# Attention stage: separate self and cross loads of K and Q with their own semaphores, and a re-timed order of row-maximum tiles and shift steps

A Trainium2 kernel in raw Bass, reviewed for correctness before it was run.

## The reference

~~~python
import numpy as np
import jax
import jax.numpy as jnp
def _softmax(x, axis=-1):
    return jax.nn.softmax(x, axis=axis)
def _gelu(x):
    return jax.nn.gelu(x, approximate=True)
def _silu(x):
    return jax.nn.silu(x)
def _sigmoid(x):
    return jax.nn.sigmoid(x)
def _layernorm(x, axis=-1, eps=1e-05):
    m = jnp.mean(x, axis=axis, keepdims=True)
    v = jnp.var(x, axis=axis, keepdims=True)
    return (x - m) / jnp.sqrt(v + eps)
def _scatter_add(tgt, idx, src, axis=0):
    return tgt.at[idx].add(src)
def _segment_sum(src, seg, n):
    return jax.ops.segment_sum(src, seg, n)
kernel_name = 'mk_flamingo_gated_d1_seqx_r4_e72141'
def setup_inputs(seed: int=0):
    np.random.seed(seed)
    _w = jnp.asarray
    def _rec_inputs():
        import jax
        import jax.numpy as jnp
        _rk = jax.random.key(seed)
        x = -0.0002928 + 1 * jax.random.normal(jax.random.fold_in(_rk, 1), (8, 512, 256), jnp.float32)
        _lenS = 512 - jax.random.randint(jax.random.fold_in(_rk, 7), (8,), 0, max(1, 512 // 4) + 1, jnp.int32)
        _lenS2 = 1601 - jax.random.randint(jax.random.fold_in(_rk, 8), (8,), 0, max(1, 1601 // 4) + 1, jnp.int32)
        _ctx_512P = jax.random.normal(jax.random.fold_in(_rk, 11), (8, 16, 128), jnp.float32)
        _ctx_512c = jax.random.dirichlet(jax.random.fold_in(_rk, 511), 0.3 * jnp.ones((16,), jnp.float32), (8, 1601))
        _ctx_512t = jnp.einsum('bsk,bkd->bsd', _ctx_512c, _ctx_512P)
        _ctx_512t = _ctx_512t * jax.lax.rsqrt(jnp.mean(jnp.square(_ctx_512t)) + 1e-12) * 0.953939
        ctx_512 = 0.00222621 + 0.99962 * (_ctx_512t + 0.3 * jax.random.normal(jax.random.fold_in(_rk, 611), (8, 1601, 128), jnp.float32))
        _g = jax.random.normal(jax.random.fold_in(_rk, 9001), (2, 1), jnp.float32)
        _g = jnp.sign(_g) * jnp.maximum(jnp.abs(_g), 1.0) + (_g == 0) * 1.0
        g_xattn = _g[0]
        g_ffn = _g[1]
        return (x, ctx_512, g_xattn, g_ffn)
    x, ctx_512, g_xattn, g_ffn = _rec_inputs()
    def _L0_xattn_setup():
        import jax, jax.numpy as jnp
        import numpy as np
        B, T, TC, C, CC, H = (2, 512, 128, 256, 128, 16)
        D = C // H
        def _heads(t):
            b, l, _ = t.shape
            return t.reshape(b, l, H, D).transpose(0, 2, 1, 3)
        key = jax.random.key(seed)
        ks = jax.random.split(key, 18)
        w = lambda k, i, o: jax.random.normal(k, (i, o), jnp.float32) / np.sqrt(i).astype(np.float32)
        return {'x': jax.random.normal(ks[0], (B, T, C), jnp.float32), 'cross_input': jax.random.normal(ks[1], (B, TC, CC), jnp.float32), 'Wk': w(ks[2], C, C), 'bk': jnp.zeros((C,), jnp.float32), 'Wq': w(ks[3], C, C), 'bq': jnp.zeros((C,), jnp.float32), 'Wv': w(ks[4], C, C), 'bv': jnp.zeros((C,), jnp.float32), 'Wck': w(ks[5], CC, C), 'bck': jnp.zeros((C,), jnp.float32), 'Wcq': w(ks[6], C, C), 'bcq': jnp.zeros((C,), jnp.float32), 'Wcv': w(ks[7], CC, C), 'bcv': jnp.zeros((C,), jnp.float32), 'Wp': w(ks[8], C, C), 'bp': jnp.zeros((C,), jnp.float32)}
    _L0_xattn_all = _L0_xattn_setup()
    _L0_xattn_in = {k: v for k, v in _L0_xattn_all.items() if k in ('Wk', 'bk', 'Wq', 'bq', 'Wv', 'bv', 'Wck', 'bck', 'Wcq', 'bcq', 'Wcv', 'bcv', 'Wp', 'bp')}
    del _L0_xattn_all
    def _L0_ffn_setup():
        import jax, jax.numpy as jnp
        import numpy as np
        H, I, E, NS, C = (256, 256, 6, 2, 2)
        TOPK = 2
        TEMP = 1.0
        EPS = 1e-06
        key = jax.random.key(seed)
        ks = jax.random.split(key, 20)
        sd = 0.02
        inp = {'x': jax.random.normal(ks[0], (4, 512, H), jnp.float32), 'router_W': jax.random.normal(ks[1], (C, H, E), jnp.float32) * sd, 'router_b': jax.random.normal(ks[2], (C, E), jnp.float32) * sd, 'gate_bias': jax.random.normal(ks[3], (C, E), jnp.float32) * sd, 'exp_Wup': jax.random.normal(ks[4], (E, H, I), jnp.float32) * sd, 'exp_bup': jnp.zeros((E, I), jnp.float32), 'exp_Wg': jax.random.normal(ks[5], (E, I, I), jnp.float32) * sd, 'exp_bg': jnp.zeros((E, I), jnp.float32), 'exp_Wdown': jax.random.normal(ks[6], (E, I, H), jnp.float32) * sd, 'exp_bdown': jnp.zeros((E, H), jnp.float32), 'share_Wup': jax.random.normal(ks[7], (H, NS * I), jnp.float32) * sd, 'share_bup': jnp.zeros((NS * I,), jnp.float32), 'share_Wg': jax.random.normal(ks[8], (I, I), jnp.float32) * sd, 'share_bg': jnp.zeros((I,), jnp.float32), 'share_Wdown': jax.random.normal(ks[9], (I, H), jnp.float32) * sd, 'share_bdown': jnp.zeros((H,), jnp.float32), 'norm_w': jnp.ones((C, H), jnp.float32)}
        return inp
    _L0_ffn_all = _L0_ffn_setup()
    _L0_ffn_in = {k: v for k, v in _L0_ffn_all.items() if k in ('router_W', 'router_b', 'gate_bias', 'exp_Wup', 'exp_bup', 'exp_Wg', 'exp_bg', 'exp_Wdown', 'exp_bdown', 'share_Wup', 'share_bup', 'share_Wg', 'share_bg', 'share_Wdown', 'share_bdown', 'norm_w')}
    del _L0_ffn_all
    return {'x': x, 'ctx_512': ctx_512, 'g_xattn': g_xattn, 'g_ffn': g_ffn, 'L0_xattn_Wk': _L0_xattn_in['Wk'], 'L0_xattn_bk': _L0_xattn_in['bk'], 'L0_xattn_Wq': _L0_xattn_in['Wq'], 'L0_xattn_bq': _L0_xattn_in['bq'], 'L0_xattn_Wv': _L0_xattn_in['Wv'], 'L0_xattn_bv': _L0_xattn_in['bv'], 'L0_xattn_Wck': _L0_xattn_in['Wck'], 'L0_xattn_bck': _L0_xattn_in['bck'], 'L0_xattn_Wcq': _L0_xattn_in['Wcq'], 'L0_xattn_bcq': _L0_xattn_in['bcq'], 'L0_xattn_Wcv': _L0_xattn_in['Wcv'], 'L0_xattn_bcv': _L0_xattn_in['bcv'], 'L0_xattn_Wp': _L0_xattn_in['Wp'], 'L0_xattn_bp': _L0_xattn_in['bp'], 'L0_ffn_router_W': _L0_ffn_in['router_W'], 'L0_ffn_router_b': _L0_ffn_in['router_b'], 'L0_ffn_gate_bias': _L0_ffn_in['gate_bias'], 'L0_ffn_exp_Wup': _L0_ffn_in['exp_Wup'], 'L0_ffn_exp_bup': _L0_ffn_in['exp_bup'], 'L0_ffn_exp_Wg': _L0_ffn_in['exp_Wg'], 'L0_ffn_exp_bg': _L0_ffn_in['exp_bg'], 'L0_ffn_exp_Wdown': _L0_ffn_in['exp_Wdown'], 'L0_ffn_exp_bdown': _L0_ffn_in['exp_bdown'], 'L0_ffn_share_Wup': _L0_ffn_in['share_Wup'], 'L0_ffn_share_bup': _L0_ffn_in['share_bup'], 'L0_ffn_share_Wg': _L0_ffn_in['share_Wg'], 'L0_ffn_share_bg': _L0_ffn_in['share_bg'], 'L0_ffn_share_Wdown': _L0_ffn_in['share_Wdown'], 'L0_ffn_share_bdown': _L0_ffn_in['share_bdown'], 'L0_ffn_norm_w': _L0_ffn_in['norm_w']}
def reference(x, ctx_512, g_xattn, g_ffn, L0_xattn_Wk, L0_xattn_bk, L0_xattn_Wq, L0_xattn_bq, L0_xattn_Wv, L0_xattn_bv, L0_xattn_Wck, L0_xattn_bck, L0_xattn_Wcq, L0_xattn_bcq, L0_xattn_Wcv, L0_xattn_bcv, L0_xattn_Wp, L0_xattn_bp, L0_ffn_router_W, L0_ffn_router_b, L0_ffn_gate_bias, L0_ffn_exp_Wup, L0_ffn_exp_bup, L0_ffn_exp_Wg, L0_ffn_exp_bg, L0_ffn_exp_Wdown, L0_ffn_exp_bdown, L0_ffn_share_Wup, L0_ffn_share_bup, L0_ffn_share_Wg, L0_ffn_share_bg, L0_ffn_share_Wdown, L0_ffn_share_bdown, L0_ffn_norm_w):
    import jax
    import jax.numpy as jnp
    def _L0_xattn_ref(x, cross_input, Wk, bk, Wq, bq, Wv, bv, Wck, bck, Wcq, bcq, Wcv, bcv, Wp, bp):
        import jax, jax.numpy as jnp
        import numpy as np
        B, T, TC, C, CC, H = (2, 512, 128, 256, 128, 16)
        D = C // H
        def _heads(t):
            b, l, _ = t.shape
            return t.reshape(b, l, H, D).transpose(0, 2, 1, 3)
        scale = np.float32(1.0 / np.sqrt(D))
        q = _heads(x @ Wq + bq)
        k = _heads(x @ Wk + bk)
        v = _heads(x @ Wv + bv)
        att = jnp.einsum('bhqd,bhkd->bhqk', q, k) * scale
        causal = jnp.tril(jnp.ones((T, T), bool))
        att = jnp.where(causal[None, None], att, -jnp.inf)
        y = jnp.einsum('bhqk,bhkd->bhqd', jax.nn.softmax(att, axis=-1), v)
        qc = _heads(x @ Wcq + bcq)
        kc = _heads(cross_input @ Wck + bck)
        vc = _heads(cross_input @ Wcv + bcv)
        attc = jnp.einsum('bhqd,bhkd->bhqk', qc, kc) * scale
        y = y + jnp.einsum('bhqk,bhkd->bhqd', jax.nn.softmax(attc, axis=-1), vc)
        y = y.transpose(0, 2, 1, 3).reshape(x.shape[0], T, C)
        return y @ Wp + bp
    def _L0_ffn_ref(x, router_W, router_b, gate_bias, exp_Wup, exp_bup, exp_Wg, exp_bg, exp_Wdown, exp_bdown, share_Wup, share_bup, share_Wg, share_bg, share_Wdown, share_bdown, norm_w):
        import jax, jax.numpy as jnp
        import numpy as np
        H, I, E, NS, C = (256, 256, 6, 2, 2)
        TOPK = 2
        TEMP = 1.0
        EPS = 1e-06
        B, S, Hd = x.shape
        xf = x.reshape(-1, Hd)
        for j in range(C):
            residual = xf
            gate = (xf @ router_W[j] + router_b[j]) / TEMP
            biased = gate + gate_bias[j]
            _, ids = jax.lax.top_k(biased, TOPK)
            sel = (ids[:, :, None] == jnp.arange(E)[None, None, :]).any(axis=1)
            weights = jax.nn.softmax(jnp.where(sel, gate, -jnp.inf), axis=-1)
            h = jnp.einsum('nh,ehi->eni', xf, exp_Wup) + exp_bup[:, None, :]
            h = jax.nn.silu(jnp.einsum('eni,eij->enj', h, exp_Wg) + exp_bg[:, None, :]) * h
            eo = jnp.einsum('eni,eih->enh', h, exp_Wdown) + exp_bdown[:, None, :]
            combined = jnp.einsum('ne,enh->nh', weights, eo)
            s = (xf @ share_Wup + share_bup).reshape(-1, NS, I)
            s = jax.nn.silu(s @ share_Wg + share_bg) * s
            share_out = (s @ share_Wdown + share_bdown).sum(axis=1)
            z = combined + share_out
            y = residual + z
            y = y * jax.lax.rsqrt(jnp.mean(y * y, axis=-1, keepdims=True) + EPS) * norm_w[j]
            xf = y
        return xf.reshape(B, S, Hd)
    x = x + jnp.tanh(g_xattn[0]) * _L0_xattn_ref(_layernorm(x, axis=-1), ctx_512, L0_xattn_Wk, L0_xattn_bk, L0_xattn_Wq, L0_xattn_bq, L0_xattn_Wv, L0_xattn_bv, L0_xattn_Wck, L0_xattn_bck, L0_xattn_Wcq, L0_xattn_bcq, L0_xattn_Wcv, L0_xattn_bcv, L0_xattn_Wp, L0_xattn_bp)
    x = x + jnp.tanh(g_ffn[0]) * _L0_ffn_ref(_layernorm(x, axis=-1), L0_ffn_router_W, L0_ffn_router_b, L0_ffn_gate_bias, L0_ffn_exp_Wup, L0_ffn_exp_bup, L0_ffn_exp_Wg, L0_ffn_exp_bg, L0_ffn_exp_Wdown, L0_ffn_exp_bdown, L0_ffn_share_Wup, L0_ffn_share_bup, L0_ffn_share_Wg, L0_ffn_share_bg, L0_ffn_share_Wdown, L0_ffn_share_bdown, L0_ffn_norm_w)
    return x
_drawn_inputs = setup_inputs
def setup_inputs(seed=0):
    import zlib
    import numpy as np
    out = dict(_drawn_inputs(seed))
    spreads = {'L0_xattn_bk': (0.0, 0.8),
     'L0_xattn_bq': (0.0, 0.453),
     'L0_xattn_bv': (0.0, 0.1),
     'L0_xattn_bck': (0.0, 0.8),
     'L0_xattn_bcq': (0.0, 0.334),
     'L0_xattn_bcv': (0.0, 0.1),
     'L0_xattn_bp': (0.0, 0.1),
     'L0_ffn_exp_bup': (0.0, 0.8),
     'L0_ffn_exp_bg': (0.0, 0.602),
     'L0_ffn_exp_bdown': (0.0, 0.1),
     'L0_ffn_share_bup': (0.0, 0.506),
     'L0_ffn_share_bg': (0.0, 0.289),
     'L0_ffn_share_bdown': (0.0, 0.1),
     'L0_ffn_norm_w': (1.0, 0.2)}
    factors = {'L0_ffn_exp_Wup': 3.325, 'L0_ffn_exp_Wg': 4.328, 'L0_ffn_exp_Wdown': 3.128}
    for name, (base, spread) in spreads.items():
        noise = np.random.default_rng([zlib.crc32(name.encode()), seed]).standard_normal(out[name].shape)
        drawn = base * np.exp(spread * noise) if base else spread * noise
        out[name] = jnp.asarray(drawn.astype(out[name].dtype))
    for name, factor in factors.items():
        out[name] = (out[name] * factor).astype(out[name].dtype)
    return out
~~~

## The kernel before

This version passed the check below.

Parts that the change does not touch are left out, as marked.

~~~python
from contextlib import ExitStack
import numpy as np
import concourse.bass as bass
import concourse.mybir as mybir
from concourse.alu_op_type import AluOpType as ALU
ACT = mybir.ActivationFunctionType
AX = mybir.AxisListType
F32, F32R, BF16 = mybir.dt.float32, mybir.dt.float32r, mybir.dt.bfloat16
P = 128
B, T, C = 8, 512, 256
H, D = 16, 16
TC, CC = 1601, 128
KC = C // P
QT = T // P
G = 4
NG = H // G
NI = B * NG
GC = G * D
NK = T + TC
CTXT = -(-TC // P)
NKT = QT + CTXT
LASTK = TC - (CTXT - 1) * P
TCE = TC + TC % 2
SCALE = 1.0 / float(np.sqrt(D))
NEG = -3.0e38
NE, NS, NL, IW = 6, 2, 2, 256
NX = NE + NS
LN_EPS, RMS_EPS = 1e-5, 1e-6
QPART = [0, 1, 2, 0, 1, 0]
KPART = [0, 0, 0, 1, 1, 2]
KROWS = D * len(QPART)
SROWS = KROWS + 3
# ... lines 33 to 36 left out
class Res:
    def __init__(self, nc, ctx, prefix):
        self.nc, self.ctx, self.prefix, self.spare, self.sems = nc, ctx, prefix, {}, []
    def sb(self, name, shape, dt=F32):
        return self.ctx.enter_context(self.nc.sbuf_tensor(self.prefix + name, shape, dt))
    def ps(self, name, shape, dt=F32):
        return self.ctx.enter_context(self.nc.psum_tensor(self.prefix + name, shape, dt))
    def sem(self, name):
        s = self.ctx.enter_context(self.nc.semaphore(self.prefix + name))
        self.sems.append(s)
        return s
    def prime(self, credit=()):
        extra = dict(credit)
        with self.nc.Block() as block:
            @block.gpsimd
            def _(pool):
                for s in self.sems:
                    pool.sem_inc(s, 1 + extra.get(s.name, 0))
    def carrier(self, eng):
        if id(eng) not in self.spare:
            self.spare[id(eng)] = self.sem(f"spare{len(self.spare)}")
        eng.sem_inc(self.spare[id(eng)], 1)
def wait(eng, sem, count):
    eng.wait_ge(sem, count + 1)
def mm3(pe, out, wH, wL, xH, xL, start, stop):
    pe.matmul(out, wL, xH, start=start, stop=False)
    pe.matmul(out, wH, xL, start=False, stop=False)
    return pe.matmul(out, wH, xH, start=False, stop=stop)
def stage_project(nc, a, QS, KS, VS, idf):
    with ExitStack() as ctx:
# ... lines 67 to 82 left out
        NR = 7
        rem = r_.sb("rem", [P, NR, T])
        NBANK = 6
# ... lines 86 to 94 left out
        CH = [402, 400, 400, 400]
        outs = [("q", 0, 0, "q0"), ("q", 1, 0, "q0"), ("q", 0, 1, "q1"), ("q", 1, 1, "q1"),
                ("k", 2, 0, "k0"), ("k", 2, 1, "k1"), ("vs", 0), ("vs", 2)]
        NSELF = len(outs)
# ... lines 99 to 104 left out
        NO = len(outs)
        split = [k for k, o in enumerate(outs) if o[0] in "qkc"]
        rank = {k: j for j, k in enumerate(split)}
        NSP = len(split)
# ... lines 109 to 119 left out
        with nc.Block() as block:
            @block.sync
            def _(sp):
# ... lines 123 to 140 left out
                def body(b, more):
                    if more:
                        wait(sp, s_xn, QT * (b + 1))
                        sp.dma_start(xin[:, :, :], a["x"][bass.ds(b + 1, 1)].rearrange("o (t p) c -> p (o t) c", p=P)).then_inc(s_x, 16)
                        wait(sp, s_ctxL, b + 1)
                        wait(sp, s_ctxH, b + 1)
                        sp.dma_start(ctxr[:, 0:TC], a["ctxT"][bass.ds(b + 1, 1)].rearrange("o c t -> (o c) t")).then_inc(s_c, 16)
                    for tag in ("q0", "q1", "k0", "k1", "c0", "c1"):
                        write(b, tag)
# ... lines 150 to 251 left out
            def _(act):
# ... lines 253 to 257 left out
                def x_high(n):
                    wait(act, s_out, NO * n if isinstance(n, int) and n == 0 else NO * (n - 1) + NSELF)
                    for c in range(KC):
                        wait(act, s_T, KC * n + c + 1)
# ... lines 262 to 301 left out
            def _(pe):
# ... lines 303 to 309 left out
                def body(b, more):
                    for k, o in enumerate(outs):
# ... lines 312 to 320 left out
                        if o[0] in "qk":
                            w, cg = o[1], o[2]
                            for c in range(KC):
                                cols = slice(cg * P, (cg + 1) * P)
                                ins = mm3(pe, bank[:, :], wH[:, w, c, cols], wL[:, w, c, cols], xH[:, c, :], xL[:, c, :],
                                          c == 0, c == KC - 1)
                        elif o[0] == "vs":
                            for i in range(2):
                                tok = slice((o[1] + i) * P, (o[1] + i + 1) * P)
                                for c in range(KC):
                                    ins = mm3(pe, bank[:, i * C:(i + 1) * C], xH[:, c, tok], xL[:, c, tok],
                                              wH[:, 3, c, :], wL[:, 3, c, :], c == 0, c == KC - 1)
                        elif o[0] == "c":
                            cols = slice(o[2] * P, (o[2] + 1) * P)
                            at, n = o[1], o[4]
                            ins = mm3(pe, bank[:, 0:n], cH[:, 0, cols], cL[:, 0, cols], ctxH[:, at:at + n],
                                      ctxL[:, at:at + n], True, True)
                        else:
                            for i in range(2):
                                tt = o[1] + i
                                if tt >= CTXT:
                                    continue
                                rows = LASTK if tt == CTXT - 1 else P
                                tok = slice(tt * P, tt * P + rows)
                                ins = mm3(pe, bank[0:rows, i * C:(i + 1) * C], ctxH[:, tok], ctxL[:, tok],
                                          cH[:, 1, :], cL[:, 1, :], True, True)
                        ins.then_inc(s_out, 1)
                wait(pe, s_wL, 6)
                transpose_x(0)
                with pe.Fori(0, B - 1) as b:
                    body(b, True)
                body(B - 1, False)
def stage_attend(nc, QS, KS, VS, YS, idf, idb, mq, mk):
    with ExitStack() as ctx:
        r_ = Res(nc, ctx, "at_")
        K = [r_.sb(f"K{u}", [SROWS, G, NK], BF16) for u in range(2)]
        Q = [r_.sb(f"Q{u}", [SROWS, 2, G, T], BF16) for u in range(2)]
        vraw = [r_.sb(f"vraw{u}", [P, NKT, GC]) for u in range(2)]
        V = [r_.sb(f"V{u}", [P, NKT, G, 2 * D]) for u in range(2)]
        Pt = [r_.sb(f"P{u}", [P, G, T]) for u in range(2)]
        part = r_.sb("part", [P, 2, G, QT, 2])
        mx = r_.sb("mx", [P, 2, G * QT])
        sh = [r_.sb(f"sh{k}", [G * QT, 3, P], BF16) for k in range(2)]
        rest = r_.sb("rest", [G * QT, 1, P])
        O = [r_.sb(f"O{k}", [P, T]) for k in range(2)]
        den = r_.sb("den", [P, 2, QT, G])
        yk = [r_.sb(f"y{k}", [P, QT, G, D]) for k in range(2)]
        ysum = [r_.sb(f"ysum{u}", [P, QT, GC]) for u in range(2)]
        NB = 3
        ST = [r_.ps(f"ST{i}", [P, T]) for i in range(NB)]
        R = [r_.ps(f"R{i}", [P, 2, T]) for i in range(2)]
        OP = r_.ps("OP", [P, T])
        s_ld = [r_.sem(f"ld{u}") for u in range(2)]
        s_vld = [r_.sem(f"vld{u}") for u in range(2)]
        (s_cst, s_v, s_st, s_ex, s_av, s_fill, s_drain, s_oe, s_ya, s_pm, s_sr, s_rc) = (
            r_.sem(n) for n in ("cst", "v", "st", "ex", "av", "fill", "drain", "oe", "ya", "pm", "sr", "rc"))
        s_y0 = r_.sem("y0")
        s_yst = [r_.sem(f"yst{u}") for u in range(2)]
        s_shD, s_shd = ([r_.sem(f"{n}{k}") for k in range(2)] for n in ("shD", "shd"))
        SELF, CROSS = 0, 1
        LAST = NKT - 1
        def key_tile(s):
            return QT + s if s < CTXT else s - CTXT
        def kind_of(s):
            return CROSS if s < CTXT else SELF
        XC = -(-TC // 4)
        XOFF = [[0, TC // 4], [2 * (TC // 4), TC - XC]]
        assert all(o1 - o0 <= XC for o0, o1 in XOFF) and XOFF[1][0] <= XOFF[0][1] + XC and XC <= T
        mtiles = [("x", h, q, half) for h in range(G) for q in range(QT) for half in range(2)]
        NMX = len(mtiles)
        mtiles += [("s", h, q) for h in range(G) for q in (0, 2)]
        NM = len(mtiles)
        NST = NKT * G
        def schedule():
            tail = {s: 1 for s in range(4)}
            first, last = 3, LAST - 3
            self_next = NM - NMX - sum(tail.values())
            ev, mt, mn = [], NMX + self_next, 0
            for s in range(NKT):
                ms = [("MAX", mt + k, 0) for k in range(tail.get(s, 0))]
                mt += len(ms)
                upto = mn
                if first <= s <= last:
                    upto = (s - first + 1) * NMX // (last - first + 1)
                elif s > last:
                    upto = NMX + (s - last) * self_next // (LAST - last)
                ms += [("MAX", m, 1) for m in range(mn, upto)]
                mn = upto
                n_st = (s + 1, 0) if s < LAST else (0, 1)
                st = [("ST", n_st[0], n_st[1], h) for h in range(G)]
                if s == LAST:
                    ms = [None, None] + ms
                ev += [e for e in [st[0]] + ms[:1] + [st[1]] + ms[1:2] + [st[2], ("AV", s, 0)] + ms[2:3] + [st[3]] if e]
                if s == 5:
                    ev.append(("SHIFT", SELF, 0))
                if s == last + 1:
                    ev.append(("SHIFT", CROSS, 1))
                ev += ms[3:]
                if s == CTXT or s == LAST:
                    ev.append(("OUT", CROSS if s == CTXT else SELF, 0))
            assert mt == NM and mn == NMX + self_next
            return ev
        body_events = schedule()
        first_events = [e for e in body_events if e[0] in ("MAX", "SHIFT") and e[2] == 1]
        first_events += [("ST", 0, 1, h) for h in range(G)]
        last_events = [e for e in body_events if e[2] == 0]
        def slots(evs):
            return [e for e in evs if e[0] in ("MAX", "SHIFT", "OUT")]
        n_first, n_body = len(slots(first_events)), len(slots(body_events))
        assert n_body % 2 == 0
        def slot(i, evs, e):
            k = slots(evs).index(e) + (0 if evs is first_events else n_first)
            return (k if evs is first_events else n_body * i + k), R[k % 2]
        def loop(eng, body):
            body(-1, -1, 1, first_events)
            with eng.Fori(0, NI // 2 - 1) as it:
                for u in range(2):
                    body(2 * it + u, it, u, body_events)
            body(NI - 2, NI // 2 - 1, 0, body_events)
            body(NI - 1, NI // 2 - 1, 1, last_events)
        def st_cols(s):
            return 0 if s < CTXT else key_tile(s) * P
        def st_rows(s):
            return LASTK if s == CTXT - 1 else P
        r_.prime()
        with nc.Block() as block:
            @block.sync
            def _(sp):
                def load(i, u):
                    for r in range(len(QPART)):
                        rows = slice(r * D, (r + 1) * D)
                        k = KS[KPART[r]].rearrange("(i h d) c -> i h d c", i=NI, h=G)[bass.ds(i, 1)]
                        sp.dma_start(K[u][rows], k.rearrange("o h d c -> (o d) h c")).then_inc(s_ld[u], 16)
                        q = QS[QPART[r]].rearrange("(i h d) (k c) -> i h d k c", i=NI, h=G, k=2)[bass.ds(i, 1)]
                        for k2 in range(2):
                            sp.dma_start(Q[u][rows, k2], q[:, :, :, k2].rearrange("o h d c -> (o d) h c")).then_inc(s_ld[u], 16)
                    sp.dma_start(vraw[u][:, :, :], VS[bass.ds(i, 1)].rearrange("o p t c -> (o p) t c")).then_inc(s_vld[u], 16)
                def shift_rows(kind, n, u):
                    wait(sp, s_shD[kind], n + 1)
                    for p in range(3):
                        sp.dma_start(Q[u][KROWS + p:KROWS + p + 1, kind], sh[kind][:, p]).then_inc(s_shd[kind], 16)
                def store(n, u):
                    wait(sp, s_ya, n)
                    sp.dma_start(YS[bass.ds(n, 1)].rearrange("o p t c -> (o p) t c"), ysum[u][:, :, :]).then_inc(s_yst[u], 16)
                def body(i, it, u, evs):
                    if evs is first_events:
                        load(0, 0)
                        shift_rows(CROSS, 0, 0)
                        wait(sp, s_y0, 1)
                        return
                    if evs is body_events:
                        wait(sp, s_st, NST * i)
                        r_.carrier(sp)
                        wait(sp, s_v, i)
                        load(i + 1, 1 - u)
                    store(i, 1 - u)
                    shift_rows(SELF, i, u)
                    if evs is body_events:
                        shift_rows(CROSS, i + 1, 1 - u)
                loop(sp, body)
                store(NI, 1)
                wait(sp, s_yst[0], 16 * (NI // 2))
                wait(sp, s_yst[1], 16 * (NI // 2 + 1))
            @block.gpsimd
            def _(pool):
                for u in range(2):
                    pool.memset(V[u][:, :, :, D:2 * D], 1.0).then_inc(s_cst, 1)
                pool.memset(ysum[1][:, :, :], 0.0).then_inc(s_y0, 1)
                def body(i, it, u, evs):
                    if evs is not last_events:
                        nit = it if u == 0 else it + 1
                        wait(pool, s_vld[1 - u], 16 * (nit + 1))
                        if evs is body_events:
                            wait(pool, s_av, NKT * i)
                        r_.carrier(pool)
                        pool.tensor_copy(V[1 - u][:, :, :, 0:D],
                                         vraw[1 - u][:, :, :].rearrange("p t (h d) -> p t h d", h=G)).then_inc(s_v, 1)
                    if evs is first_events:
                        return
                    k, _ = slot(i, evs, ("OUT", SELF, 0))
                    wait(pool, s_drain, k + 1)
                    wait(pool, s_yst[u], 16 * (it + u))
                    pool.tensor_tensor(ysum[u][:, :, :].rearrange("p t c -> p (t c)"),
                                       yk[0][:, :, :, :].rearrange("p t h d -> p (t h d)"),
                                       yk[1][:, :, :, :].rearrange("p t h d -> p (t h d)"), ALU.add).then_inc(s_ya, 1)
                loop(pool, body)
            @block.vector
            def _(dve):
                for u in range(2):
                    dve.memset(K[u][KROWS:SROWS, :, :], 1.0).then_inc(s_cst, 1)
                def reduce_tile(m, k, buf, n):
                    tile = mtiles[m]
                    if tile[0] == "s":
                        _, h, q = tile
                        for j in range(2):
                            col = h * QT + q + j
                            ins = dve.tensor_reduce(mx[:, SELF, col:col + 1], buf[:, j, 0:(q + j + 1) * P], AX.X, ALU.max)
                    else:
                        _, h, q, half = tile
                        ins = dve.tensor_reduce(part[:, half, h, q, 0:1], buf[:, :, 0:XC], AX.XY, ALU.max)
                    ins.then_inc(s_drain, 1)
                    if m == NMX - 1:
                        wait(dve, s_drain, k + 1)
                        dve.tensor_tensor(mx[:, CROSS, :], part[:, 0, :, :, 0].rearrange("p h q -> p (h q)"),
                                          part[:, 1, :, :, 0].rearrange("p h q -> p (h q)"), ALU.max).then_inc(s_pm, 1)
                def shift_parts(kind, n, k, buf):
                    t, rem, out = buf[0:G * QT, 0, 0:P], rest[:, 0], sh[kind]
                    own = 2 * (2 * n + (1 if kind == SELF else 0))
                    wait(dve, s_shd[kind], 48 * n)
                    dve.tensor_scalar(out[:, 0], t, -1.0, None, ALU.mult).then_inc(s_sr, 1)
                    wait(dve, s_sr, own + 1)
# ... lines 532 to 534 left out
                    wait(dve, s_sr, own + 2)
                    dve.tensor_tensor(out[:, 2], rem, out[:, 1], ALU.subtract).then_inc(s_shD[kind], 1)
                def output(kind, n, buf):
                    t = buf[:, 0, :].rearrange("p (q h e) -> p q h e", q=QT, h=G)
                    dve.reciprocal(den[:, kind], t[:, :, :, D]).then_inc(s_rc, 1)
                    wait(dve, s_rc, 2 * n + (2 if kind == SELF else 1))
                    wait(dve, s_ya, n)
                    dk = bcast(den[:, kind].rearrange("p q (h o) -> p (q h) o", o=1), D, 2)
# ... lines 543 to 557 left out
            def _(act):
                def exp(n, u, s, h, first):
                    rows, c0 = st_rows(s), st_cols(s)
                    wait(act, s_st, NST * n + s * G + h + 1)
                    if h == 0 and not first:
                        wait(act, s_av, NKT * n + s - 1)
                    act.activation(Pt[(s + u) % 2][0:rows, h, c0:T], ST[(s * G + h) % NB][0:rows, c0:T], ACT.Exp,
                                   scale=SCALE).then_inc(s_ex, 1)
                def body(i, it, u, evs):
                    for e in evs:
                        if e[0] == "ST":
                            exp(i + e[2], u if e[2] == 0 else 1 - u, e[1], e[3], evs is first_events)
                        elif e[0] == "AV" and e[1] in (CTXT - 1, LAST):
                            kind = kind_of(e[1])
                            wait(act, s_av, NKT * i + e[1] + 1)
                            act.activation(O[kind][:, :], OP[:, :], ACT.Copy).then_inc(s_oe, 1)
                loop(act, body)
            @block.tensor
            def _(pe):
                def max_tile(u, m, buf):
                    tile = mtiles[m]
                    if tile[0] == "s":
                        _, h, q = tile
                        for j in range(2):
                            w = (q + j + 1) * P
                            pe.matmul(buf[:, j, 0:w], Q[u][0:KROWS, SELF, h, (q + j) * P:w], K[u][0:KROWS, h, 0:w],
                                      start=True, stop=True)
                            ins = pe.matmul(buf[:, j, w - P:w], idb[:, :], mq[:, :], start=False, stop=True,
                                            skip_group_check=True)
                    else:
                        _, h, q, half = tile
                        for j in range(2):
                            at = T + XOFF[half][j]
                            ins = pe.matmul(buf[:, j, 0:XC], Q[u][0:KROWS, CROSS, h, q * P:(q + 1) * P],
                                            K[u][0:KROWS, h, at:at + XC], start=True, stop=True)
                    return ins
                def scores(n, u, s, h):
                    kind, t = kind_of(s), s * G + h
                    if h == 0 and s in (0, CTXT):
                        wait(pe, s_shd[kind], 48 * (n + 1))
                    if t >= NB:
                        wait(pe, s_ex, NST * n + t - NB + 1)
                    elif not isinstance(n, int) or n > 0:
                        wait(pe, s_ex, NST * (n - 1) + max(x for x in range(NST) if x % NB == t % NB) + 1)
                    rows, c0 = st_rows(s), st_cols(s)
                    keys = slice(key_tile(s) * P, key_tile(s) * P + rows)
                    out = ST[t % NB]
                    ins = pe.matmul(out[0:rows, c0:T], K[u][:, h, keys], Q[u][:, kind, h, c0:T], start=True,
                                    stop=True)
                    if kind == SELF:
                        ins = pe.matmul(out[:, c0:c0 + P], idb[:, :], mk[:, :], start=False, stop=True,
                                        skip_group_check=True)
                    ins.then_inc(s_st, 1)
                def values(i, u, s):
                    wait(pe, s_ex, NST * i + (s + 1) * G)
                    if s == 0:
                        wait(pe, s_v, i + 1)
                        wait(pe, s_oe, 2 * i)
                    if s == CTXT:
                        wait(pe, s_oe, 2 * i + 1)
                    rows, c0 = st_rows(s), st_cols(s)
                    for h in range(G):
                        ins = pe.matmul(OP[32 * h:32 * h + 2 * D, c0:T], V[u][0:rows, key_tile(s), h, :],
                                        Pt[(s + u) % 2][0:rows, h, c0:T],
                                        start=s in (0, CTXT), stop=s >= CTXT or s == CTXT - 1, skip_group_check=True)
                    ins.then_inc(s_av, 1)
                def body(i, it, u, evs):
                    for e in evs:
                        n, un = i + e[2], u if e[2] == 0 else 1 - u
                        if e[0] == "ST":
                            scores(n, un, e[1], e[3])
                            continue
                        if e[0] == "AV":
                            values(i, u, e[1])
                            continue
                        k, buf = slot(i, evs, e)
                        if evs is not first_events or k >= 2:
                            wait(pe, s_drain, k - 1)
                        if e[0] == "MAX":
                            if e[1:] == (0, 1):
                                nit = it if u == 0 else it + 1
                                wait(pe, s_ld[1 - u], 16 * 3 * len(QPART) * (nit + 1))
                            ins = max_tile(un, e[1], buf)
                        elif e[0] == "SHIFT":
                            if e[1] == SELF:
                                wait(pe, s_drain, slot(i, evs, ("MAX", NM - 1, 0))[0] + 1)
                            else:
                                wait(pe, s_pm, n + 1)
                            ins = pe.transpose(buf[0:G * QT, 0, 0:P], mx[:, e[1], :], idf[:, :])
                        else:
                            wait(pe, s_oe, 2 * n + (1 if e[1] == CROSS else 2))
                            for q in range(QT):
                                ins = pe.transpose(buf[:, 0, q * P:(q + 1) * P], O[e[1]][:, q * P:(q + 1) * P], idf[:, :])
                        ins.then_inc(s_fill, 1)
                wait(pe, s_cst, 4)
                loop(pe, body)
def stage_fold(nc, a, w):
    with ExitStack() as ctx:
        r_ = Res(nc, ctx, "fo_")
        NU = 2
        upT, up, wg, wd = ([r_.sb(f"{n}{u}", [P, KC, IW]) for u in range(NU)] for n in ("upT", "up", "wg", "wd"))
        bg = r_.sb("bg", [P, NX, KC])
        comb = [r_.ps(f"comb{u}", [P, KC, IW]) for u in range(NU)]
        bias = [r_.ps(f"bias{u}", [P, T]) for u in range(NU)]
        s_b, s_H, s_L, s_c, s_cH, s_cL, s_bi, s_bo = (r_.sem(n) for n in ("b", "H", "L", "c", "cH", "cL", "bi", "bo"))
        s_ld = [r_.sem(f"ld{u}") for u in range(NU)]
        NIT = NX // NU
        r_.prime()
        with nc.Block() as block:
            @block.sync
            def _(sp):
                sp.dma_start(bg[:, :, :], a["bg"]).then_inc(s_b, 16)
                sp.dma_start(w["bu"][:, :, :], a["bup"]).then_inc(s_b, 16)
                sp.dma_start(w["bd"][:, :], a["bd"]).then_inc(s_b, 16)
                wait(sp, s_b, 48)
                with sp.Fori(0, NIT) as it:
                    for u in range(NU):
                        e = NU * it + u
                        wait(sp, s_L, 2 * NU * it)
                        r_.carrier(sp)
                        wait(sp, s_bi, NU * it)
                        r_.carrier(sp)
                        for dst, src in ((upT, "WupT"), (up, "Wup"), (wg, "Wg"), (wd, "Wd")):
                            sp.dma_start(dst[u][:, :, :], a[src][bass.ds(e, 1)].rearrange("o (k p) n -> p (o k) n", p=P)
                                         ).then_inc(s_ld[u], 16)
            @block.scalar
            def _(act):
                with act.Fori(0, NIT) as it:
                    for u in range(NU):
                        e = NU * it + u
                        wait(act, s_ld[u], 64 * (it + 1))
                        for raw, h in ((up, "uH"), (wd, "dH")):
                            act.activation(w[h][:, bass.ds(e, 1)].rearrange("p o k n -> p (o k) n"), raw[u][:, :, :],
                                           ACT.Copy).then_inc(s_H, 1)
                        wait(act, s_c, e + 1)
                        act.activation(w["cH"][:, bass.ds(e, 1)].rearrange("p o k n -> p (o k) n"), comb[u][:, :, :],
                                       ACT.Copy).then_inc(s_cH, 1)
            @block.vector
            def _(dve):
# ... lines 697 to 701 left out
                with dve.Fori(0, NIT) as it:
                    for u in range(NU):
# ... lines 704 to 710 left out
                        dve.tensor_tensor(w["bc"][:, bass.ds(e, 1)].rearrange("p o k -> p (o k)"), bias[u][:, 0:KC],
                                          bg[:, bass.ds(e, 1)].rearrange("p o k -> p (o k)"), ALU.add).then_inc(s_bo, 1)
            @block.tensor
            def _(pe):
                wait(pe, s_b, 48)
                with pe.Fori(0, NIT) as it:
                    for u in range(NU):
                        e = NU * it + u
                        wait(pe, s_ld[u], 64 * (it + 1))
                        wait(pe, s_bo, NU * it)
                        for m in range(KC):
# ... lines 722 to 731 left out
def stage_mix(nc, a, YS, X1S, FS, tg, idf):
    with ExitStack() as ctx:
# ... lines 734 to 736 left out
        NU = 2
# ... lines 738 to 747 left out
        NIT = B // NU
        r_.prime()
        with nc.Block() as block:
            @block.sync
            def _(sp):
# ... lines 753 to 755 left out
                with sp.Fori(0, NIT) as it:
                    for u in range(NU):
# ... lines 758 to 760 left out
                        for g in range(NG):
                            sp.dma_start(y[u][:, :, g * GC:(g + 1) * GC],
                                         YS[bass.ds(NG * b + g + 1, 1)].rearrange("o p t c -> (o p) t c")).then_inc(s_ld[u], 16)
                        sp.dma_start(x[u][:, :, :], a["x"][bass.ds(b, 1)].rearrange("o (t p) c -> p (o t) c", p=P)
                                     ).then_inc(s_ld[u], 16)
            @block.gpsimd
            def _(pool):
# ... lines 768 to 770 left out
                with pool.Fori(0, NIT) as it:
                    for u in range(NU):
                        b = NU * it + u
                        wait(pool, s_ld[u], 16 * (NG + 1) * (it + 1))
                        pool.tensor_tensor(x[u][:, :, :], x[u][:, :, :], bp[:, :, :], ALU.add).then_inc(s_xb, 1)
                    for u in range(NU):
# ... lines 777 to 780 left out
            def _(act):
# ... lines 782 to 785 left out
                with act.Fori(0, NIT) as it:
# ... lines 787 to 792 left out
                    for u in range(NU):
                        b = NU * it + u
                        wait(act, s_x1, QT // 2 * (b + 1))
                        act.dma_start(X1S[bass.ds(b, 1)].rearrange("o p t c -> (o p) t c"), x1[u][:, :, :]).then_inc(s_so[u], 16)
                        wait(act, s_xf, QT * (b + 1))
                        act.dma_start(FS[bass.ds(b, 1)].rearrange("o p t c -> (o p) t c"), xf[u][:, :, :]).then_inc(s_so[u], 16)
                for u in range(NU):
                    wait(act, s_so[u], 32 * NIT)
            @block.vector
            def _(dve):
                wait(dve, s_wH, 1)
                dve.tensor_tensor(wL[:, :, :], wraw[:, :, :], wH[:, :, :].bitcast(F32), ALU.subtract).then_inc(s_wL, 1)
                with dve.Fori(0, NIT) as it:
# ... lines 806 to 811 left out
                    for u in range(NU):
# ... lines 813 to 822 left out
                        for t in range(QT):
                            ins = dve.bn_stats(st6[u][:, t, :], x1[u][:, t, :])
                        ins.then_inc(s_st, 1)
                        wait(dve, s_st, b + 1)
                        r_.carrier(dve)
                        for t in range(QT):
# ... lines 829 to 839 left out
            def _(pe):
                wait(pe, s_wL, 1)
                with pe.Fori(0, NIT) as it:
                    for u in range(NU):
                        b = NU * it + u
                        wait(pe, s_ld[u], 16 * (NG + 1) * (it + 1))
                        wait(pe, s_yL, KC * b)
                        for c in range(KC):
# ... lines 848 to 861 left out
def stage_experts(nc, a, FS, w, idf):
    with ExitStack() as ctx:
# ... lines 864 to 873 left out
        RA = 4
# ... lines 875 to 877 left out
        Z = [r_.sb(f"Z{u}", [P, QT, C]) for u in range(2)]
# ... lines 879 to 882 left out
        GH = [r_.ps(f"GH{i}", [P, T]) for i in range(4)]
        Dn = [r_.ps(f"D{i}", [P, 2, C]) for i in range(2)]
        XT, RB = r_.ps("XT", [P, T]), r_.ps("RB", [P, T])
# ... lines 886 to 890 left out
        NM = NL * B
        ORDER = [NE + i for i in range(NS)] + list(range(NE))
        NDN = NX - NS + 1
        NDB = 2 * NDN
        LAST = NX - 1
        assert NX == 8 and NS == 2 and RA == 4
        REST = [("U", 1), ("tSq",), ("WT",), ("U", 2), ("tMs",), ("D", 1), ("U", 3), ("tNorm",), ("D", 2), ("tSt",),
                ("nT", 0), ("U", 4), ("D", 3), ("nT", 1), ("U", 5), ("D", 4), ("nR",), ("U", 6), ("nTh",), ("D", 5),
                ("U", 7), ("nGate",), ("D", 6), ("nU",), ("D", 7)]
        HEAD = [("nT", 0), ("nT", 1), ("nR",), ("nTh",), ("nGate",), ("nU",)]
        TAILS = [("tSq",), ("tMs",), ("tNorm",), ("tSt",)]
        def run(eng, do):
            def unit(m, h, u, prev, nxt):
                hp, hn = (h - 1 if u == 0 else h), (h if u == 0 else h + 1)
                for e in REST:
# ... lines 906 to 927 left out
        with nc.Block() as block:
            @block.sync
            def _(sp):
# ... lines 931 to 935 left out
                for j in range(NL):
                    sp.dma_start(nw[:, j], a["norm_w"][j:j + 1, :].to_broadcast([P, C])).then_inc(s_c, 16)
                def load(m, u):
                    sp.dma_start(xs[u][:, :, :], FS[bass.ds(m % B, 1)].rearrange("o p t c -> (o p) t c")).then_inc(s_ld[u], 16)
                for m in range(2):
                    load(m, m)
# ... lines 942 to 946 left out
                with sp.Fori(B // 2, NM // 2) as h:
                    for u in range(2):
                        m = 2 * h + u
                        wait(sp, s_z, 2 + NDB * (m - 2) + 2)
                        wait(sp, s_st[u], 16 * (h - B // 2 + 1))
                        load(m, u)
                for u in range(2):
                    wait(sp, s_st[u], 16 * (NM // 2))
            @block.gpsimd
            def _(pool):
# ... lines 957 to 974 left out
            def _(dve):
# ... lines 976 to 980 left out
                GN = 18
# ... lines 982 to 1022 left out
                def do(e, m, u, h):
# ... lines 1024 to 1044 left out
                    elif e[0] == "D":
                        d = e[1] - 1
                        for k in range(2):
                            wait(dve, s_dn, NDB * (m + 1) + 2 * d + k + 1)
                            if d == 0:
                                if k == 0:
                                    wait(dve, s_st[u], 16 * h)
                                ins = dve.tensor_tensor(Z[u][:, 2 * k:2 * k + 2, :], Dn[k][:, :, :],
                                                        xs[u][:, 2 * k:2 * k + 2, :], ALU.add)
# ... lines 1054 to 1072 left out
            def _(act):
                wait(act, s_c, 16 * (1 + 2 * NL * QT + NL))
                act.activation(rw[:, :, :, 0:NE], rraw[:, :, :, :], ACT.Copy).then_inc(s_rwH, 1)
                def do(e, m, u, h):
# ... lines 1077 to 1100 left out
                    elif e[0] == "tSt":
                        wait(act, s_nrm, m + 1)
                        act.dma_start(FS[bass.ds(m % B, 1)].rearrange("o p t c -> (o p) t c"), Z[u][:, :, :]
                                      ).then_inc(s_st[u], 16)
                run(act, do)
            @block.tensor
            def _(pe):
# ... lines 1108 to 1119 left out
                UP = [0]
                def do(e, m, u, h):
                    if e[0] == "nT":
                        c = e[1]
                        if c == 0:
                            wait(pe, s_ld[u], 16 * (h + 1))
                        wait(pe, s_xL, KC * m + c)
                        for t in range(QT):
# ... lines 1128 to 1168 left out
def stage_finish(nc, X1S, FS, tg, out):
    with ExitStack() as ctx:
        r_ = Res(nc, ctx, "fi_")
        NU = 2
# ... lines 1173 to 1177 left out
        with nc.Block() as block:
            @block.sync
            def _(sp):
                with sp.Fori(0, B // NU) as it:
                    for u in range(NU):
                        b = NU * it + u
                        wait(sp, s_so[u], 16 * it)
                        sp.dma_start(x1[u][:, :, :], X1S[bass.ds(b, 1)].rearrange("o p t c -> (o p) t c")).then_inc(s_ld[u], 16)
                        sp.dma_start(y[u][:, :, :], FS[bass.ds(b, 1)].rearrange("o p t c -> (o p) t c")).then_inc(s_ld[u], 16)
            @block.vector
            def _(dve):
                with dve.Fori(0, B // NU) as it:
                    for u in range(NU):
                        b = NU * it + u
                        wait(dve, s_ld[u], 32 * (it + 1))
                        dve.scalar_tensor_tensor(flat(y[u]), flat(y[u]), tg[:, 1:2], flat(x1[u]), ALU.mult, ALU.add
                                                 ).then_inc(s_s, 1)
# ... lines 1195 to 1230 left out
def build(nc, a, out):
    QS = nc.dram_tensor("q_parts", [3, NI * GC, 2 * T], BF16).ap()
    KS = nc.dram_tensor("k_parts", [3, NI * GC, NK], BF16).ap()
    VS = nc.dram_tensor("v_items", [NI, P, NKT, GC], F32).ap()
    YS = nc.dram_tensor("y_items", [NI + 1, P, QT, GC], F32).ap()
    X1S = nc.dram_tensor("x1_blocks", [B, P, QT, C], F32).ap()
    FS = nc.dram_tensor("ffn_blocks", [B, P, QT, C], F32).ap()
# ... lines 1238 to 1266 left out
def kernel(**inputs):
# ... lines 1268 to 1271 left out
    aps = {n: nc.dram_tensor("in_" + n, v.shape, mybir.dt.from_np(v.dtype), kind="ExternalInput").ap()
           for n, v in arrays.items()}
    out = nc.dram_tensor("out", (B, T, C), F32, kind="ExternalOutput").ap()
# ... lines 1275 to 1278 left out
~~~

## The change

The load of one item's K and Q is split into a cross half and a self half, each counted on its own semaphore per buffer. The cross half of item i+2 can then be fetched as soon as the cross scores of item i are finished. With cross operands present from the start of an item, the row-maximum tiles for the next item are spread from step 0 to step 11. Six of the eight self tiles follow in steps 12 to 16, the last two come at steps 2 and 5 of the next item, and the self shift moves later into it.

~~~diff
--- before.py
+++ after.py
@@ -369,9 +369,9 @@
         NB = 3
         ST = [r_.ps(f"ST{i}", [P, T]) for i in range(NB)]
         R = [r_.ps(f"R{i}", [P, 2, T]) for i in range(2)]
         OP = r_.ps("OP", [P, T])
-        s_ld = [r_.sem(f"ld{u}") for u in range(2)]
+        s_ld = [[r_.sem(f"ld{k}{u}") for u in range(2)] for k in range(2)]
         s_vld = [r_.sem(f"vld{u}") for u in range(2)]
         (s_cst, s_v, s_st, s_ex, s_av, s_fill, s_drain, s_oe, s_ya, s_pm, s_sr, s_rc) = (
             r_.sem(n) for n in ("cst", "v", "st", "ex", "av", "fill", "drain", "oe", "ya", "pm", "sr", "rc"))
         s_y0 = r_.sem("y0")
@@ -391,35 +391,33 @@
         mtiles += [("s", h, q) for h in range(G) for q in (0, 2)]
         NM = len(mtiles)
         NST = NKT * G
         def schedule():
-            tail = {s: 1 for s in range(4)}
-            first, last = 3, LAST - 3
-            self_next = NM - NMX - sum(tail.values())
-            ev, mt, mn = [], NMX + self_next, 0
+            tail = {2: 1, 5: 1}
+            nxt = {12: 2, 13: 1, 14: 1, 15: 1, 16: 1}
+            last = 11
+            mt, mn, upto = NM - sum(tail.values()), 0, 0
+            assert sum(nxt.values()) == mt - NMX
+            ev = []
             for s in range(NKT):
                 ms = [("MAX", mt + k, 0) for k in range(tail.get(s, 0))]
                 mt += len(ms)
-                upto = mn
-                if first <= s <= last:
-                    upto = (s - first + 1) * NMX // (last - first + 1)
-                elif s > last:
-                    upto = NMX + (s - last) * self_next // (LAST - last)
+                upto = (s + 1) * NMX // (last + 1) if s <= last else upto + nxt.get(s, 0)
                 ms += [("MAX", m, 1) for m in range(mn, upto)]
                 mn = upto
                 n_st = (s + 1, 0) if s < LAST else (0, 1)
                 st = [("ST", n_st[0], n_st[1], h) for h in range(G)]
                 if s == LAST:
                     ms = [None, None] + ms
                 ev += [e for e in [st[0]] + ms[:1] + [st[1]] + ms[1:2] + [st[2], ("AV", s, 0)] + ms[2:3] + [st[3]] if e]
-                if s == 5:
+                if s == 7:
                     ev.append(("SHIFT", SELF, 0))
                 if s == last + 1:
                     ev.append(("SHIFT", CROSS, 1))
                 ev += ms[3:]
                 if s == CTXT or s == LAST:
                     ev.append(("OUT", CROSS if s == CTXT else SELF, 0))
-            assert mt == NM and mn == NMX + self_next
+            assert mt == NM and mn == NM - sum(tail.values())
             return ev
         body_events = schedule()
         first_events = [e for e in body_events if e[0] in ("MAX", "SHIFT") and e[2] == 1]
         first_events += [("ST", 0, 1, h) for h in range(G)]
@@ -445,17 +443,20 @@
         r_.prime()
         with nc.Block() as block:
             @block.sync
             def _(sp):
-                def load(i, u):
+                def load(kind, n, u):
+                    cols = slice(T, NK) if kind == CROSS else slice(0, T)
                     for r in range(len(QPART)):
                         rows = slice(r * D, (r + 1) * D)
-                        k = KS[KPART[r]].rearrange("(i h d) c -> i h d c", i=NI, h=G)[bass.ds(i, 1)]
-                        sp.dma_start(K[u][rows], k.rearrange("o h d c -> (o d) h c")).then_inc(s_ld[u], 16)
-                        q = QS[QPART[r]].rearrange("(i h d) (k c) -> i h d k c", i=NI, h=G, k=2)[bass.ds(i, 1)]
-                        for k2 in range(2):
-                            sp.dma_start(Q[u][rows, k2], q[:, :, :, k2].rearrange("o h d c -> (o d) h c")).then_inc(s_ld[u], 16)
-                    sp.dma_start(vraw[u][:, :, :], VS[bass.ds(i, 1)].rearrange("o p t c -> (o p) t c")).then_inc(s_vld[u], 16)
+                        k = KS[KPART[r]].rearrange("(i h d) c -> i h d c", i=NI, h=G)[bass.ds(n, 1)]
+                        sp.dma_start(K[u][rows, :, cols], k[:, :, :, cols].rearrange("o h d c -> (o d) h c")
+                                     ).then_inc(s_ld[kind][u], 16)
+                        q = QS[QPART[r]].rearrange("(i h d) (k c) -> i h d k c", i=NI, h=G, k=2)[bass.ds(n, 1)]
+                        sp.dma_start(Q[u][rows, kind], q[:, :, :, kind].rearrange("o h d c -> (o d) h c")
+                                     ).then_inc(s_ld[kind][u], 16)
+                def load_values(n, u):
+                    sp.dma_start(vraw[u][:, :, :], VS[bass.ds(n, 1)].rearrange("o p t c -> (o p) t c")).then_inc(s_vld[u], 16)
                 def shift_rows(kind, n, u):
                     wait(sp, s_shD[kind], n + 1)
                     for p in range(3):
                         sp.dma_start(Q[u][KROWS + p:KROWS + p + 1, kind], sh[kind][:, p]).then_inc(s_shd[kind], 16)
@@ -463,19 +464,27 @@
                     wait(sp, s_ya, n)
                     sp.dma_start(YS[bass.ds(n, 1)].rearrange("o p t c -> (o p) t c"), ysum[u][:, :, :]).then_inc(s_yst[u], 16)
                 def body(i, it, u, evs):
                     if evs is first_events:
-                        load(0, 0)
+                        load(CROSS, 0, 0)
+                        load(SELF, 0, 0)
+                        load_values(0, 0)
+                        load(CROSS, 1, 1)
                         shift_rows(CROSS, 0, 0)
                         wait(sp, s_y0, 1)
                         return
                     if evs is body_events:
                         wait(sp, s_st, NST * i)
                         r_.carrier(sp)
+                        load(SELF, i + 1, 1 - u)
                         wait(sp, s_v, i)
-                        load(i + 1, 1 - u)
+                        load_values(i + 1, 1 - u)
                     store(i, 1 - u)
                     shift_rows(SELF, i, u)
+                    if not isinstance(i, int):
+                        wait(sp, s_st, NST * i + CTXT * G)
+                        r_.carrier(sp)
+                        load(CROSS, i + 2, u)
                     if evs is body_events:
                         shift_rows(CROSS, i + 1, 1 - u)
                 loop(sp, body)
                 store(NI, 1)
@@ -633,11 +642,11 @@
                         k, buf = slot(i, evs, e)
                         if evs is not first_events or k >= 2:
                             wait(pe, s_drain, k - 1)
                         if e[0] == "MAX":
-                            if e[1:] == (0, 1):
+                            if e[1:] in ((0, 1), (NMX, 1)):
                                 nit = it if u == 0 else it + 1
-                                wait(pe, s_ld[1 - u], 16 * 3 * len(QPART) * (nit + 1))
+                                wait(pe, s_ld[CROSS if e[1] == 0 else SELF][1 - u], 16 * 2 * len(QPART) * (nit + 1))
                             ins = max_tile(un, e[1], buf)
                         elif e[0] == "SHIFT":
                             if e[1] == SELF:
                                 wait(pe, s_drain, slot(i, evs, ("MAX", NM - 1, 0))[0] + 1)
~~~

## The check

The check is the build for the chip, then a run in the instruction-level simulator with its race detector on. The run must end, and the outputs must be finite and agree with the reference within bounds. The ways it can end:

A. it passes
B. a data race: two accesses to the same memory (SBUF, PSUM or DRAM) that nothing orders, a PSUM bank conflict among them
C. a semaphore race: a wait that different increments can meet, or an increment or clear that is not ordered with a wait and can change what the wait sees
D. deadlock or hang: instructions wait on each other for ever, whether the build finds the cycle, the simulator stops, or the run times out
E. NaN or inf turns up in an output or on the way
F. wrong values: finite, but they differ from the reference by more than the check allows
G. a read of memory that was never written or still holds another tile's data, or an access out of bounds
H. the build refuses the kernel: no space, an operand or instruction that the hardware rules do not allow, or a check of the builder such as low-precision accumulation
I. the chip stops the program with an error

## The review, before the run

Constants: CTXT=13, NKT=17, LAST=16, NMX=32, NM=40, NST=68, NI=32.

**Reuse of K and Q (highest risk).**
- The new `load(CROSS, i + 2, u)` overwrites K[u] columns T:NK and Q[u][0:96, CROSS]. Their readers are the cross MAX tiles of item i, run in body i-1, and the cross scores of item i.
- The wait `NST * i + CTXT * G` is 68i+52. That is exactly the increment of scores(i, s=12, h=3). PE runs in order, so the earlier MAX reads are covered too.
- After that point PE reads only columns 0:512 of K[u] and Q[u][:, SELF]. Those bytes are disjoint from the load.
- `load(SELF, i + 1, 1 - u)` waits for 68i, when every score of item i-1 is done. That item's last self MAX tiles came earlier in PE order.
- The vraw load still follows `wait(sp, s_v, i)`.

**Load counts.**
- One load is 6×2 DMAs, or 192, and PE waits for `16 * 2 * len(QPART) * (nit + 1)`.
- For u=0 the next item is 2it+1, the (it+1)-th load of parity 1. For u=1 it is 2it+2, the (it+2)-th of parity 0. Both match `nit`. The first body has nit=0.
- Cross items 0 and 1 load up front. The Fori covers i=0..29 and loads 2..31. Bodies 30 and 31 receive integer `i` and skip the load.
- Self item 0 loads up front, and bodies 0..30 load 1..31.
- No increments mix on one semaphore. The next load of a parity is issued after an s_st value that lies beyond PE's wait on the previous one.

**Schedule.**
- `upto` reaches 32 at s=11, then 34, 35, 36, 37, 38. mt runs 38 to 40, so both asserts hold.
- n_body = 40+2+2 = 44, which is even. n_first = 38+1 = 39. The last body's slots continue without a gap: 44·30+82, then 44·31+39.
- MAX 39 (s=5) precedes SHIFT SELF (s=7), which precedes the self scores (issued at s=12).
- MAX 31 (s=11) raises s_pm before SHIFT CROSS (s=12). The next item's cross score comes at s=16.
- MAX(32,1) at s=12 overwrites mx SELF only after its fill, which follows the SHIFT SELF transpose.
- Shifts still alternate CROSS n, SELF n, CROSS n+1, so `own` on s_sr remains right.
- ST and AV keep their relative order, so ACT's waits are unaffected.

**Deadlock.**
- SP in body i runs: self load, values, store of item i-1, self shift rows, cross load, cross shift rows.
- The self shift rows depend on s=7. The cross-load wait needs only score 52, issued at s=11. Neither needs anything SP issues later.
- PE's self scores need the shift rows that SP has already queued. PE's MAX(0,1) in body i needs a load issued in body i-1, or in the first body.
- In the first body both loads of item 0 are issued before `shift_rows(CROSS, 0, 0)` waits. MAX(32,1) therefore cannot block that chain.
- Pool's add of item i-1, which SP's store awaits, needs nothing from body i.

**Other checks.**
- Shift rows go to partitions 96..98, which the loads never touch. DVE's rewrite of `sh` still waits for `48 * n`.
- The sliced `k[:, :, :, cols]` keeps h, d and c strides and merges only a size-one dimension, as before.
- All of NK is loaded before use. The rows of ones are counted by s_cst.
- PSUM allocation, SBUF allocation and arithmetic are unchanged. The largest s_ld value falls.
- Semaphore names ld00 to ld11 are unique.

**Least trusted place.** K is laid out [SROWS, G, NK], so a cross load and concurrent self reads interleave head by head in the same partitions. A detector that used bounding ranges would report a race. The earlier passing `stage_mix` already has four unordered DMAs writing interleaved columns of `y[u]`, which points to exact footprints. That evidence is partial.

Chances: A 86%, B 5%, C 2%, D 3%, E 0.5%, F 1%, G 0.5%, H 1.5%, I 0.5%.
Forecast: A.

## The result

The version passed the check.

## Why

The change rests on a column split. A cross load writes K[u] from column 512 on and `Q[u][rows, CROSS]`. A self load writes K[u] columns 0 to 511 and `Q[u][rows, SELF]`. Each half needs its own last reader to be finished, and each has its own wait.

**Cross half.** With CTXT=13, G=4 and NST=68, `wait(sp, s_st, NST * i + CTXT * G)` asks for 68i+52. That value is reached by the score for s=12, h=3 of item i, the last read of cross columns for that item. The cross maximum tiles of item i run one body earlier in the same PE order. Waiting only for 68i would have let the load overwrite keys that scores of item i still read.

**Self half.** `wait(sp, s_st, NST * i)` comes before `load(SELF, i + 1, 1 - u)`. It covers all scores of item i-1, the previous tenant of that buffer. The last two self maximum tiles of that item, at s=2 and s=5, precede its final scores on PE.

**Load counts.** Each load is 12 DMAs, or 192 increments, and PE waits for `16 * 2 * len(QPART) * (nit + 1)`. Each half and parity has its own semaphore. Keeping the old factor 3 would have asked for 288 on the first load, and PE would have stopped there.

**Ends of the loop.** Cross items 0 and 1 are loaded in the first body. The Fori bodies i=0..29 load items 2..31. `if not isinstance(i, int):` skips bodies 30 and 31. Without it, body 30 would have addressed item 32, outside KS and QS.

**Start-up order.** In `first_events` the cross shift comes after maximum tiles 32 and 33. Tile 32 waits for the self load of item 0. SP issues `load(SELF, 0, 0)` before `shift_rows(CROSS, 0, 0)`. With those two exchanged, SP would wait for a shift standing behind a tile whose load SP had not issued: a deadlock.

**Steady order.** In body i, the self load and the value load come first on SP, and the self shift rows and the cross load follow. The self shift at s=7 and the score 68i+52 at s=11 both come before PE's tile 32 at s=12, whose load is already issued. Tile 0 uses a load issued in the preceding body, or in the first body for item 1.

**Schedule numbers.** The next-item tiles reach 32 at s=11, then 34, 35, 36, 37 and 38. Two tail tiles make 40. A body has 40+2+2=44 slots, which is even, so the two R buffers keep alternating across trips. The self shift (s=7) stays ahead of the next cross shift (s=12). Reversed, the cross shift of item n+1 would wait on `s_sr` for 4n+5 while only 4n+3 had been counted, and the Vector engine would hang.

The altered forms above are counted from the code and were not run. No earlier failing attempt is shown.

The evidence leaves two things open. Nothing in the code orders a self load against the cross maximum tiles of the same item, which read other columns of the same partitions, or a cross load against the self scores of the item still in its buffer. The pass fits a detector that compares exact footprints, but its method is not shown. The Vector and ACT lines that are left out, such as the waits on `s_fill`, are covered only by the pass as a whole.

## On a chip

No chip run is shown, and a simulator pass says nothing certain about real DMA timing or about how much the earlier cross load gains. The handshakes themselves should carry over: the Trainium skill's page "DMA: Bandwidth & Descriptors" says data has landed once the full completion count has arrived, and the code waits for the full 192 of a load on a semaphore that no other load in flight shares.

## The review in hindsight

The forecast was right. The deciding step was splitting the buffer by columns and finding the last reader of each half: the review tied `NST * i + CTXT * G` to "scores(i, s=12, h=3)" and then noted that PE reads only columns 0:512 and the SELF side of Q after it. Counting the loads at both ends of the loop and walking SP's order against PE's closed the hang cases.

Its least trusted place, a detector working on bounding ranges, was a fair doubt, since a cross load and the self scores still reading that buffer really are unordered. The pass goes against it. The review admitted that its comparison with `stage_mix` was only partial support.

One small gap: it did not look at the added `r_.carrier(sp)` call. The call only increments a spare semaphore, and no wait on one appears in the printed code, so the conclusion did not depend on it.

## What to carry to other kernels

When one load is split into parts that are refilled at different times, name the last reader of each part and check that the wait before the refill cannot be met until that reader has finished. Recount every completion wait against the new number of DMAs, and give each part and buffer its own semaphore; the DMA page of the Trainium skill reports that transfers in flight together on one semaphore can let a wait for one of them pass early. Then check the first body and the last bodies by hand, both for items loaded twice, never or out of range, and for a queue that waits before issuing what the other side needs first.
